# A change to a kernel

A Trainium2 kernel in raw Bass. Each change is traced through the code before it is run; then its result is given, and at the end why.

## The inputs

From the reference program:

~~~python
kernel_name = 'mk_xattn_seq_d2_seqx_r8_d05f78'
~~~

The reference program's inputs, by name, type and shape:

~~~text
x: float32 [16, 256, 160]
ctx_2048: float32 [16, 64, 256]
fside_S_0: float32 [256]
L0_xattn_W_q: float32 [160, 160]
L0_xattn_W_k: float32 [256, 160]
L0_xattn_W_v: float32 [256, 160]
L0_xattn_W_k_ip: float32 [256, 160]
L0_xattn_W_v_ip: float32 [256, 160]
L0_xattn_W_out: float32 [160, 160]
L0_xattn_b_out: float32 [160]
L1_xattn_Wq: float32 [160, 160]
L1_xattn_Wk: float32 [160, 256]
L1_xattn_Wv: float32 [160, 256]
L1_xattn_Wk_ip: float32 [160, 256]
L1_xattn_Wv_ip: float32 [160, 256]
L1_xattn_Wo: float32 [160, 160]
L1_xattn_bo: float32 [160]
~~~

## The kernel

This version passes the check below. Parts that the changes do not touch are left out, as marked.

~~~python
from contextlib import ExitStack
import numpy as np
import concourse.bass as bass
from concourse import mybir
F32 = mybir.dt.float32
BF16 = mybir.dt.bfloat16
ALU = mybir.AluOpType
ACT = mybir.ActivationFunctionType
AX_X = mybir.AxisListType.X
B, S, C, E, T = 16, 256, 160, 256, 64
H, D = 20, 8
N_IP = 4
PAIRS, R = H // 2, 2 * D
HC = C // 2
HP = PAIRS // 2
ROWS = B * S
NT = (T - N_IP, T)
# ... lines 18 to 23 left out
KR = 16 * len(Q_PARTS)
KM = KR + 4
V_COLS, NUM0, SUM0, QUAD0, VW_COLS = 16, 16, 24, 26, 32
KE = 2
IP_ROW = 32
Z1 = IP_ROW + H * N_IP
STEPS_UNROLLED = 4
N_G = 2 * B
C_ID, C_KHH, C_MV0, C_MV1, C_MHH0, C_MHH1, C_QSEL, C_MVH, C_ONE, C_END = np.cumsum(
    [0, 128, 2, 16, 16, 2, 2, VW_COLS, 2 * H, 128]).tolist()
def constants():
# ... lines 35 to 38 left out
    for layer, (mv, mhh) in enumerate(((C_MV0, C_MHH0), (C_MV1, C_MHH1))):
# ... lines 40 to 45 left out
    for half in range(2):
        for ch in range(HC):
            c[ch, C_MVH + half * H + (half * HC + ch) // D] = 1
    c[:, C_ONE:C_ONE + 128] = 1
    rows = np.zeros((2, 4, 128), np.float32)
    for layer in range(2):
        for part in range(2):
            for hh in range(2):
                rows[layer, 2 * part + hh, hh * NT[layer]:(hh + 1) * NT[layer]] = 1
    bf16 = mybir.dt.np(BF16)
    return c, rows.astype(bf16), np.eye(128).astype(bf16)
class At:
    def __init__(self, base, i=None):
        self.base, self.i = base, i
    def n(self, mul=1, add=0):
        v = self.base * mul + add
        return v if self.i is None else self.i * (STEPS_UNROLLED * mul) + v
    def block(self, mul=1, add=0):
        v = self.base // 2 * mul + add
        return v if self.i is None else self.i * (STEPS_UNROLLED // 2 * mul) + v
    def plus(self, k):
        return At(self.base + k, self.i)
    @property
    def layer(self):
        return self.base // B
def need(eng, sem, n):
    if not isinstance(n, int) or n > 0:
        eng.wait_ge(sem, n)
# ... lines 74 to 124 stand in the diff
            else:
                continue
            f = (w, t + d, k)
            order.append((t, f))
            plan[f] = bank, last.get(bank)
            last[bank] = f
    return order, plan
def xattn_kernel(nc, xT, ctxT, ctx0, ctx1, side, WQ, WK, WKIP, WV, WVIP, WO0, WREM, WOP, WO1, BO,
                 consts, ones_rows, ident16, outT):
    order, plan = bank_users()
    with ExitStack() as stack:
        def sb(name, shape, dt=F32):
            return stack.enter_context(nc.sbuf_tensor(name, shape, dt))
        def sem(name):
            return stack.enter_context(nc.semaphore(name))
        cst = sb("cst", [128, C_END])
        id16 = sb("id16", [128, 128], BF16)
        wq = [sb(f"wq{n}", [HC, 2, C]) for n in range(2)]
        wk = [sb(f"wk{n}", [128, KE, C]) for n in range(2)]
        wkip, wvip = sb("wkip", [128, KE, C]), sb("wvip", [128, KE, C])
        wv1 = sb("wv1", [128, KE, C])
        wo0 = sb("wo0", [128, C])
        wrem = sb("wrem", [Z1, C])
        wop = sb("wop", [HC, 2, C])
        wo1 = sb("wo1", [HC, 2, C])
# ... lines 150 to 153 left out
        kt = [sb(f"kt{n}", [HC, 2, B, T]) for n in range(2)]
# ... lines 155 to 158 left out
        qp = sb("qp", [HC, 3, 2, 2 * S], BF16)
        qr = sb("qr", [HC, 2 * S])
        kmk = sb("kmk", [HC, 2, 2, 128])
        kp = sb("kp", [HC, 3, 2, 2, 128], BF16)
        krem = sb("krem", [HC, 2, 2, 128])
# ... lines 164 to 167 left out
        mt = sb("mt", [4 * PAIRS, 2, S], BF16)
# ... lines 169 to 174 left out
        cw = sb("cw", [128, 2, KE, M2[0] + T + C])
        cw1 = sb("cw1", [128, 2, KE, M2[1]])
        vpb = sb("vpb", [HC, 2, 2, Z1])
        wz = sb("wz", [Z1, 2, C])
# ... lines 179 to 182 left out
        zt = sb("zt", [128, 2, S])
        e40 = sb("e40", [128, 8, 2 * H])
        e160 = sb("e160", [128, 3, 2 * H, N_IP])
        ps = stack.enter_context(nc.psum_tensor("ps", [128, 8, 512], F32))
        w_in, rest_in = sem("w_in"), sem("rest_in")
# ... lines 188 to 191 left out
        setup_ps, setup_sb, inv_step, simw_made = sem("setup_ps"), sem("setup_sb"), sem("inv_step"), sem("simw_made")
        q_ps, q_h, q_r, q_m, q_l = (sem(f"q_{n}") for n in ("ps", "h", "r", "m", "l"))
        k_mask, k_h, k_r, k_m, k_l = (sem(f"k_{n}") for n in ("mask", "h", "r", "m", "l"))
# ... lines 195 to 197 left out
        sc_ps, red_done, m_hi, m_lo, mt_ps, mt_sb = (
            sem(n) for n in ("sc_ps", "red_done", "m_hi", "m_lo", "mt_ps", "mt_sb"))
        st_ps, exp_done, u_ps, w_done, core_done = (sem(n) for n in ("st_ps", "exp_done", "u_ps", "w_done", "core_done"))
        vk_ps, v_made, sim_made, gram_made, simv_made = (
            sem(n) for n in ("vk_ps", "v_made", "sim_made", "gram_made", "simv_made"))
        vpb_made, vw_ps, wz_made = sem("vpb_made"), sem("vw_ps"), sem("wz_made")
        ot_sb, ot_ps, r_made, stat_made, z_made = (sem(n) for n in ("ot_sb", "ot_ps", "r_made", "stat_made", "z_made"))
# ... lines 205 to 207 left out
        pool_chain, act_chain = sem("pool_chain"), sem("act_chain")
        zt_ps, zt_sb, y_ps, y_sb, out_done = (sem(n) for n in ("zt_ps", "zt_sb", "y_ps", "y_sb", "out_done"))
        ident = cst[:, C_ID:C_ID + 128]
        def stats(lo, hi):
            return stat[:, :, :, lo:hi].rearrange("p t a c -> p (t a) c")
        def by_head(ap):
            return ap.rearrange("p (a h) -> p a h", h=2)
        def consumed(f, a):
            what, k = f[0], f[2]
            if what == "u":
                return w_done, a.n(5, k + 1)
            if what == "q":
                return q_r, a.n(1, 1)
            if what == "ot":
                return z_made, a.n(2, k + 1)
            if what == "sc":
                return red_done, a.n(6, 6 if k == 4 else k + 1)
            if what == "vk":
                return (gram_made if a.layer == 0 else v_made), a.n(1, 1)
            return {"mt": mt_sb, "zt": zt_sb, "vw": wz_made, "y": y_sb}[what], a.n(1, 1)
        def bank_of(what, a, k):
            return plan[what, a.base, k][0]
        def claim_bank(pe, what, a, k):
            if a.i is None:
                bank, before = plan[what, a.base, k]
                if before:
                    pe.wait_ge(*consumed(before, At(before[1])))
                return bank
            bank, before = plan[what, a.base + STEPS_UNROLLED, k]
            pe.wait_ge(*consumed(before, At(before[1] - STEPS_UNROLLED, a.i)))
            assert bank == plan[what, a.base, k][0]
            return bank
        def run(steps, stages, before_loop=None):
            def body(t):
                for what, d, k in stages_of(steps, t.base):
                    stages[what](t.plus(d), k)
            def program(eng):
                t = FIRST_STEP
                while t <= LAST_STEP:
                    if t in LOOPS:
                        if before_loop:
                            before_loop(t)
                        with eng.Fori(0, LOOPS[t]) as i:
                            for u in range(STEPS_UNROLLED):
                                body(At(t + u, i))
                        t += STEPS_UNROLLED * LOOPS[t]
                    else:
# ... lines 255 to 260 stand in the diff
            sp.dma_start(x[:, :, 0:2 * S], xT[:, :, 0:2 * S]).then_inc(x_in[0], 16)
            sp.dma_start(wq[0][:, :, :], WQ[0]).then_inc(w_in, 16)
            sp.dma_start(cst[:, :], consts).then_inc(w_in, 16)
            sp.dma_start(wvip[:, :, :], WVIP).then_inc(kv_in[1], 16)
            for n in range(2):
                for slot in range(2):
                    for b2 in range(2):
                        sp.dma_start(ks[n][KR:KM, slot, :, b2, :],
                                     ones_rows[n].unsqueeze(1).broadcast_to([4, PAIRS, 128])).then_inc(rows_in, 16)
            for n in range(2):
                sp.dma_start(cw[:, n, :, M2[0] + T:], WV[0]).then_inc(rest_in, 16)
            sp.dma_start(id16[:, :], ident16).then_inc(rest_in, 16)
            sp.dma_start(x[:, :, 2 * S:4 * S], xT[:, :, 2 * S:4 * S]).then_inc(x_in[1], 16)
            sp.dma_start(wk[1][:, :, :], WK[1]).then_inc(rest_in, 16)
            sp.dma_start(wop[:, :, :], WOP).then_inc(rest_in, 16)
            sp.dma_start(wrem[:, :], WREM).then_inc(rest_in, 16)
# ... lines 277 to 281 left out
            sp.dma_start(wv1[:, :, :], WV[1]).then_inc(rest_in, 16)
            sp.dma_start(x[:, :, 4 * S:], xT[:, :, 4 * S:]).then_inc(x_in[2], 16)
            def load_context(a, _):
                n = a.base % 2
                dst, src, first = ((cw[:, n, :, 0:M2[0] + T], ctx0, 0) if a.layer == 0
                                   else (cw1[:, n, :, :], ctx1, B))
                batch = fixed(sp, a.n(1, -first))
                need(sp, vk_ps, a.n(1, -1))
                sp.dma_start(dst, src[bass.ds(batch, 1)].rearrange("o p k t -> (o p) k t")).then_inc(cw_in[n], 16)
            def store(a, _):
                c = fixed(sp, a.n(S, -ROWS))
                sp.wait_ge(y_sb, a.n(1, 1))
                sp.dma_start(outT[:, :, bass.ds(c, S)], x[:, :, bass.ds(c, S)]).then_inc(out_done, 16)
            def stack_keys(a, _):
                sp.wait_ge(k_l, a.block(1, 1))
                slot = a.base // 2 % 2
                for j, part in enumerate(K_PARTS):
                    sp.dma_start(ks[a.layer][16 * j:16 * j + 16, slot, :, :, :], kp[:, part]).then_inc(k_stacked, 16)
            def stack_queries(a, _):
                sp.wait_ge(q_l, a.n(1, 1))
                slot = a.base // 2 % 2
                for j, part in enumerate(Q_PARTS):
                    sp.dma_start(qs[16 * j:16 * j + 16, slot, :, :], qp[:, part]).then_inc(q_stacked, 16)
            def stack_maxima(a, _):
                sp.wait_ge(mt_sb, a.n(1, 1))
                slot, b2 = a.base // 2 % 2, a.base % 2
                sp.dma_start(qs[KR:KM, slot, :, b2 * S:(b2 + 1) * S], mt[:, b2, :]).then_inc(m_stacked[b2], 16)
            run(SP_STEP, {"cwd": load_context, "outd": store, "kd": stack_keys, "qd": stack_queries,
                          "mtd": stack_maxima})(sp)
            sp.wait_ge(out_done, 16 * B)
        @block.tensor
        def _(pe):
            def accumulate(out, pairs_, sem_=None, **kw):
                for n, (l, r) in enumerate(pairs_):
                    last = nc.tensor.matmul(out, l, r, start=(n == 0), stop=(n == len(pairs_) - 1), **kw)
                if sem_ is not None:
                    last.then_inc(sem_, 1)
# ... lines 319 to 333 left out
            def setup(a, _):
# ... lines 335 to 337 left out
                pe.wait_ge(w_in, 32)
# ... lines 339 to 341 left out
            def keys1(a, _):
                pe.wait_ge(setup_sb, 8)
# ... lines 344 to 346 left out
            def q(a, _):
                half, lay = a.base % 2, a.layer
                if lay == 0:
                    if a.base == 0:
                        pe.wait_ge(w_in, 32)
                        pe.wait_ge(x_in[0], 16)
                    elif a.base == 2:
                        pe.wait_ge(x_in[1], 16)
                    elif a.base == 4:
                        pe.wait_ge(x_in[2], 16)
                else:
                    pe.wait_ge(y_sb, a.block(2, 2 - B))
                bank = claim_bank(pe, "q", a, 0)
                rows = bass.ds(a.block(2 * S, -lay * ROWS), 2 * S)
                accumulate(ps[0:HC, bank, :], [(wq[lay][:, h, half * HC:(half + 1) * HC], x[:, h, rows])
                                               for h in range(2)], q_ps)
            def sc(a, f):
                slot, b2 = a.base // 2 % 2, a.base % 2
                if f == 0:
                    pe.wait_ge(q_stacked, a.block(16 * len(Q_PARTS), 16 * len(Q_PARTS)))
                    pe.wait_ge(k_stacked, a.block(16 * len(K_PARTS), 16 * len(K_PARTS)))
                bank = claim_bank(pe, "sc", a, f)
                units = [(f // 2, 4 * (f % 2) + n) for n in range(4)] if f < 4 else [(n // 2, 8 + n % 2) for n in range(4)]
                for n, (tile, pair) in enumerate(units):
                    c = b2 * S + tile * 128
                    last = nc.tensor.matmul(ps[:, bank, n * 128:(n + 1) * 128], qs[0:KR, slot, pair, c:c + 128],
                                            ks[a.layer][0:KR, slot, pair, b2, :], start=True, stop=True)
                last.then_inc(sc_ps, 1)
            def mt_(a, _):
                pe.wait_ge(m_lo, a.n(1, 1))
                if a.base == 0:
# ... lines 378 to 384 stand in the diff
                slot, b2, m = a.base // 2 % 2, a.base % 2, M2[a.layer]
                if c == 0:
                    pe.wait_ge(m_stacked[b2], a.block(16, 16))
                    if a.base in (0, B):
                        pe.wait_ge(rows_in, 16 * 8)
                if a.base == 0 and c == 0:
                    pe.wait_ge(setup_sb, 12)
                need(pe, exp_done, a.n(5, c - 1))
                for n in range(2):
                    pair = 2 * c + n
                    last = nc.tensor.matmul(ps[0:m, 2 + (a.base + c) % 2, n * S:(n + 1) * S],
                                            ks[a.layer][0:KM, slot, pair, b2, 0:m],
                                            qs[0:KM, slot, pair, b2 * S:(b2 + 1) * S], start=True, stop=True)
                last.then_inc(st_ps, 1)
            def u(a, c):
# ... lines 400 to 402 left out
                need(pe, w_done, a.n(5, c - 1))
                nc.tensor.matmul(ps[0:M2[0], 4 + (a.base + c) % 2, :], gram[:, a.base % 2, :],
                                 pt[0:M2[0], a.base % 2, 2 * c:2 * c + 2, :].rearrange("p a b -> p (a b)"),
                                 start=True, stop=True).then_inc(u_ps, 1)
            def out_of(pair):
                j, grp = pair % 4, pair // 4
                return ps[32 * j:32 * j + VW_COLS, 6 + grp // 2, (grp % 2) * S:(grp % 2 + 1) * S]
            def group(grp):
                return range(4 * grp, min(4 * grp + 4, PAIRS))
            def pv(a, grp):
                if grp == 0:
                    need(pe, ot_sb, a.n(1, 0))
                    if a.base == 0:
                        pe.wait_ge(setup_sb, 12)
                    pe.wait_ge(v_made if a.layer else simv_made, a.n(1, 1))
                    if a.base in (0, B):
                        pe.wait_ge(vsum, 4)
                pe.wait_ge(exp_done, a.n(5, (2, 4, 5)[grp]))
                m = M2[a.layer]
                for pair in group(grp):
                    last = nc.tensor.matmul(out_of(pair), vb[a.layer][:, a.base % 2, pair, :],
                                            pt[0:m, a.base % 2, pair, :], start=(grp != 1),
                                            stop=(a.layer == 1), skip_group_check=True)
                if grp == 2 and a.layer == 1:
                    last.then_inc(core_done, 1)
            def quad(a, grp):
                pe.wait_ge(w_done, a.n(5, (2, 4, 5)[grp]))
                for pair in group(grp):
                    last = nc.tensor.matmul(out_of(pair), cst[0:M2[0], C_QSEL:C_QSEL + VW_COLS],
                                            wt[:, a.base % 2, pair, :], start=False, stop=True, skip_group_check=True)
                if grp == 2:
                    last.then_inc(core_done, 1)
            def vk(a, _):
                n = a.base % 2
                pe.wait_ge(cw_in[n], a.block(16, 16))
                if a.base in (0, B):
                    pe.wait_ge(rest_in, 16 * 12)
# ... lines 440 to 453 stand in the diff
                for grp in range(3):
                    p = 32 * len(group(grp))
                    last = nc.tensor.transpose(ps[:, bank, grp * 128:grp * 128 + p],
                                               ots[0:p, grp, tile * 128:(tile + 1) * 128], cst[0:p, C_ID:C_ID + p])
                last.then_inc(ot_ps, 1)
            def zt_(a, _):
                if a.layer == 0:
                    pe.wait_ge(ip_z, a.n(1, 1))
                pe.wait_ge(z_made, a.n(2, 2))
                bank = claim_bank(pe, "zt", a, 0)
                for tile in range(2):
                    for h, (lo, hi) in enumerate(((0, 128), (128, C + H * N_IP)) if a.layer == 0 else ((0, HC), (HC, C))):
                        last = nc.tensor.transpose(ps[0:hi - lo, bank, h * S + tile * 128:h * S + (tile + 1) * 128],
                                                   z[:, a.base % 2, tile, lo:hi], ident)
                last.then_inc(zt_ps, 1)
            def y(a, _):
                pe.wait_ge(zt_sb, a.n(1, 1))
                if a.layer == 0:
                    pe.wait_ge(wz_made, a.n(1, 1))
                bank = claim_bank(pe, "y", a, 0)
                for mh in range(2):
                    cols = slice(mh * HC, (mh + 1) * HC)
                    if a.layer == 0:
                        ops = [(wo0[:, cols], zt[:, 0, :]), (wz[:, a.base % 2, cols], zt[0:Z1, 1, :])]
                    else:
                        ops = [(wo1[:, h, cols], zt[0:HC, h, :]) for h in range(2)]
# ... lines 480 to 486 stand in the diff
        @block.scalar
        def _(act):
            nc.scalar.preload_act_table_set("natural_log_exp_and_others")
            for n in range(2):
                cols = slice(n * 8 * T, (n + 1) * 8 * T)
                act.dma_start(ca[:, :, cols], ctxT[:, :, cols]).then_inc(c_in[n], 16)
# ... lines 493 to 495 left out
            def keep_keys(layer, n, first):
                for half in range(2):
                    act.wait_ge(setup_ps, first + half)
                    nc.scalar.copy(kt[layer][:, half, 8 * n:8 * n + 8, 0:NT[layer]],
                                   ps[0:HC, 2 + 2 * half + n, :].rearrange("p (b t) -> p b t", t=T)[:, :, 0:NT[layer]]
                                   ).then_inc(setup_sb, 1)
            keep_keys(0, 0, 1)
            act.wait_ge(setup_ps, 4)
            for half in range(2):
                nc.scalar.copy(kt[0][:, half, :, T - N_IP:],
                               ps[0:HC, 6, half * 64:(half + 1) * 64].rearrange("p (b t) -> p b t", t=N_IP)).then_inc(setup_sb, 1)
            def setup(a, _):
                keep_keys(0, 1, 5)
                act.wait_ge(setup_ps, 9)
                nc.scalar.copy(vipt[:, :, :, :].rearrange("p h b t -> p (h b t)"), ps[0:HC, 7, 0:128]).then_inc(setup_sb, 1)
                nc.scalar.copy(inv[:, 0, :], ps[:, 7, 128:192]).then_inc(setup_sb, 1)
            def iplen(a, _):
# ... lines 513 to 516 left out
            def keys1(a, _):
                for n in range(2):
                    keep_keys(1, n, 10 + 2 * n)
            def otev(a, _):
# ... lines 521 to 523 left out
                nc.scalar.copy(ots[0:64, 2, :], ps[0:64, 7, 0:S]).then_inc(ot_sb, 1)
            def qh(a, _):
                half = a.base % 2
                act.wait_ge(q_ps, a.n(1, 1))
                need(act, q_stacked, a.block(16 * len(Q_PARTS), 0))
                nc.scalar.copy(qp[:, 0, half, :], ps[0:HC, bank_of("q", a, 0), :]).then_inc(q_h, 1)
            def qm(a, _):
                act.wait_ge(q_r, a.n(1, 1))
                nc.scalar.copy(qp[:, 1, a.base % 2, :], qr[:, :]).then_inc(q_m, 1)
            def kh(a, _):
                act.wait_ge(k_mask, a.block(1, 1))
                need(act, k_stacked, a.block(16 * len(K_PARTS), 0))
                nc.scalar.copy(kp[:, 0, :, :, :].rearrange("p a b c -> p (a b c)"), kmk[:, :, :, :].rearrange("p a b c -> p (a b c)")).then_inc(k_h, 1)
            def km(a, _):
                act.wait_ge(k_r, a.block(1, 1))
                nc.scalar.copy(kp[:, 1, :, :, :].rearrange("p a b c -> p (a b c)"), krem[:, :, :, :].rearrange("p a b c -> p (a b c)")).then_inc(k_m, 1)
            def exp(a, c):
                m = M2[a.layer]
                act.wait_ge(st_ps, a.n(5, c + 1))
                if c == 0:
                    need(act, core_done, a.n(1, -1))
                nc.scalar.activation(pt[0:m, a.base % 2, 2 * c:2 * c + 2, :].rearrange("p a b -> p (a b)"),
                                     ps[0:m, 2 + (a.base + c) % 2, :], ACT.Exp, scale=SCALE).then_inc(exp_done, 1)
            def rsq(a, _):
                act.wait_ge(ip_q2, a.n(1, 1))
                nc.scalar.activation(e40[:, 2, :], e40[:, 1, :], ACT.Ln).then_inc(act_chain, 1)
                act.wait_ge(act_chain, a.n(1, 2))
                nc.scalar.activation(e40[:, 3, :], e40[:, 2, :], ACT.Exp, scale=-0.5).then_inc(ip_rsq, 1)
            def ipe(a, _):
                act.wait_ge(ip_less, a.n(1, 1))
                nc.scalar.activation(e160[:, 2, :, :], e160[:, 1, :, :], ACT.Exp).then_inc(ip_exp, 1)
# ... lines 555 to 561 stand in the diff
                bank = bank_of("zt", a, 0)
                if a.layer == 0:
                    nc.scalar.copy(zt[:, 0, :], ps[:, bank, 0:S])
                    nc.scalar.copy(zt[0:Z1, 1, :], ps[0:Z1, bank, S:2 * S]).then_inc(zt_sb, 1)
                else:
                    nc.scalar.copy(zt[0:HC, :, :], ps[0:HC, bank, :].rearrange("p (a b) -> p a b", a=2)).then_inc(zt_sb, 1)
            run(ACT_STEP, {"otev": otev, "qh": qh, "qm": qm, "kh": kh, "km": km, "exp": exp, "rsq": rsq, "ipe": ipe,
                           "mtev": mtev, "ztev": ztev, "setup": setup, "iplen": iplen, "keys1": keys1})(act)
        @block.vector
        def _(dve):
            for n in range(2):
                nc.vector.memset(vb[n][:, :, :, :], 0.0).then_inc(zeroed, 1)
            nc.vector.memset(vpb[:, :, :, 0:IP_ROW], 0.0).then_inc(zeroed, 1)
            dve.wait_ge(c_in[0], 32)
            dve.wait_ge(c_in[1], 16)
            ipc = ca[:, :, :].rearrange("p k (b t) -> p k b t", t=T)[:, :, :, T - N_IP:]
            for e in range(KE):
                last = nc.vector.tensor_tensor(ipsq[:, e, :].rearrange("p (b t) -> p b t", t=N_IP), ipc[:, e], ipc[:, e], ALU.mult)
            last.then_inc(sq_made, 1)
            dve.wait_ge(w_in, 32)
            dve.wait_ge(zeroed, 3)
            for n, col in ((0, C_MHH0), (1, C_MHH1)):
                for ring in range(2):
                    nc.vector.tensor_copy(vb[n][:, ring, :, SUM0:SUM0 + 2],
                                          cst[0:M2[n], col:col + 2].unsqueeze(1).broadcast_to([M2[n], PAIRS, 2])).then_inc(vsum, 1)
            def qr_(a, _):
                half = a.base % 2
                dve.wait_ge(q_h, a.n(1, 1))
                need(dve, q_l, a.n(1, 0))
                nc.vector.tensor_tensor(qr[:, :], ps[0:HC, bank_of("q", a, 0), :], qp[:, 0, half, :],
                                        ALU.subtract).then_inc(q_r, 1)
            def w(a, c):
# ... lines 594 to 597 left out
                nc.vector.tensor_tensor(wt[:, r, 2 * c:2 * c + 2, :].rearrange("p a b -> p (a b)"),
                                        ps[0:M2[0], 4 + (a.base + c) % 2, :],
                                        pt[0:M2[0], r, 2 * c:2 * c + 2, :].rearrange("p a b -> p (a b)"),
                                        ALU.mult).then_inc(w_done, 1)
            def on(a, tile):
                dve.wait_ge(ot_ps, a.n(2, tile + 1))
                o = ps[:, bank_of("ot", a, tile), 0:PAIRS * VW_COLS].rearrange("p (a c) -> p a c", c=VW_COLS)
# ... lines 605 to 612 left out
                nc.vector.tensor_tensor(z[:, a.base % 2, tile, 0:C].rearrange("p (a b c) -> p a b c", b=2, c=D),
                                        o[:, :, 0:R].rearrange("p a (b c) -> p a b c", c=D),
                                        rs[:, tile, :, :].unsqueeze(3).broadcast_to([128, PAIRS, 2, D]),
                                        ALU.mult).then_inc(z_made, 1)
            def red(a, f):
                nt = NT[a.layer]
# ... lines 619 to 629 left out
            def neg(a, _):
# ... lines 631 to 633 left out
                nc.vector.tensor_scalar(mc[:, :, 0, :, :], src, -1.0, None, ALU.mult).then_inc(m_hi, 1)
                dve.wait_ge(m_hi, a.n(1, 1))
                for tile in range(2):
                    last = nc.vector.scalar_tensor_tensor(mc[:, tile, 1, :, :], src[:, tile], -1.0, mc[:, tile, 0, :, :],
                                                          ALU.mult, ALU.subtract)
                last.then_inc(m_lo, 1)
            def ipa(a, _):
                dve.wait_ge(stat_made, a.n(2, 2))
                need(dve, ip_fused, a.n(1, 0))
                nc.vector.scalar_tensor_tensor(by_head(e40[:, 0, :]), stats(8, 10), EPS2, stats(8, 10),
                                               ALU.mult, ALU.mult).then_inc(ip_least, 1)
# ... lines 645 to 648 left out
                nc.vector.tensor_scalar(e40[:, 0, :], e40[:, 1, :], -0.5, None, ALU.mult).then_inc(ip_half, 1)
            def ipm(a, _):
                dve.wait_ge(ip_fused, a.n(1, 1))
                nc.vector.tensor_reduce(e40[:, 7, :], e160[:, 0, :, :], AX_X, ALU.max).then_inc(ip_max, 1)
            def ipr(a, _):
                dve.wait_ge(ip_exp, a.n(1, 1))
                nc.vector.tensor_reduce(e40[:, 5, :], e160[:, 2, :, :], AX_X, ALU.add).then_inc(ip_sum, 1)
                dve.wait_ge(ip_sum, a.n(1, 1))
                nc.vector.reciprocal(e40[:, 6, :], e40[:, 5, :]).then_inc(ip_rec, 1)
            def vprep(a, _):
# ... lines 659 to 665 stand in the diff
                                        ALU.mult).then_inc(v_made, 1)
                if lay:
                    return
                if a.base == 0:
                    dve.wait_ge(simw_made, 1)
                need(dve, simv_made, a.n(1, 0))
                nc.vector.tensor_tensor(sim8[:, :, :], o[:, NT[0]:T].unsqueeze(1).broadcast_to([m, 2, N_IP]),
                                        simw[:, bass.ds(a.n(), 1), :, :].rearrange("p o h n -> p (o h) n"),
                                        ALU.mult).then_inc(sim_made, 1)
                nc.vector.tensor_tensor(gram[:, r, :].rearrange("p (h t) -> p h t", h=2),
                                        o[:, 0:NT[0]].unsqueeze(1).broadcast_to([m, 2, NT[0]]),
                                        cst[0:m, C_MHH0:C_MHH0 + 2].unsqueeze(2).broadcast_to([m, 2, NT[0]]),
                                        ALU.mult).then_inc(gram_made, 1)
                dve.wait_ge(sim_made, a.n(1, 1))
                nc.vector.tensor_copy(vb[0][:, r, :, NUM0:NUM0 + 8],
                                      sim8[:, :, :].rearrange("p a b -> p (a b)").unsqueeze(1).broadcast_to([m, PAIRS, 8])
                                      ).then_inc(simv_made, 1)
# ... lines 683 to 689 stand in the diff
                bank = bank_of("y", a, 0)
                rows = bass.ds(a.n(S, -a.layer * ROWS), S)
                for mh in range(2):
# ... lines 693 to 699 stand in the diff
            tt = nc.gpsimd.tensor_tensor
            def iplen(a, _):
                pool.wait_ge(setup_sb, 8)
                nc.gpsimd.tensor_scalar(inv[:, 0, :], inv[:, 0, :], EPS2, None, ALU.max).then_inc(inv_step, 1)
                pool.wait_ge(inv_step, 2)
                tt(inv[:, 2, :], inv[:, 1, :], inv[:, 1, :], ALU.mult).then_inc(inv_step, 1)
                pool.wait_ge(inv_step, 3)
                tt(inv[:, 2, :], inv[:, 2, :], inv[:, 0, :], ALU.mult).then_inc(inv_step, 1)
                pool.wait_ge(inv_step, 4)
                nc.gpsimd.tensor_scalar(inv[:, 2, :], inv[:, 2, :], -0.5 * SEM_SCALE, 1.5 * SEM_SCALE,
                                        ALU.mult, ALU.add).then_inc(inv_step, 1)
                pool.wait_ge(inv_step, 5)
                tt(inv[:, 3, :], inv[:, 2, :], inv[:, 1, :], ALU.mult).then_inc(inv_step, 1)
                pool.wait_ge(inv_step, 6)
                pool.wait_ge(w_in, 32)
                for hh in range(2):
# ... lines 716 to 755 stand in the diff
            IPC = 7
            def ipb(a, _):
                pool.wait_ge(ip_half, a.n(1, 1))
                pool.wait_ge(ip_rsq, a.n(1, 1))
                r, r2, r15 = e40[:, 3, :], e40[:, 4, :], e40[:, 2, :]
                raw = ipraw[:, a.base % 4, :, :, :].rearrange("p t a (h n) -> p (t a h) n", n=N_IP)
                ins = tt(r2, r, r, ALU.mult)
                nc.gpsimd.tensor_scalar(r15, r, 1.5, None, ALU.mult)
                nc.gpsimd.tensor_scalar(e160[:, 1, :, :], raw, SCALE, None, ALU.mult)
                linked(a, IPC, 1, ins)
                linked(a, IPC, 2, tt(r2, r2, e40[:, 0, :], ALU.mult))
                linked(a, IPC, 3, tt(r2, r2, r, ALU.mult))
                linked(a, IPC, 4, tt(r2, r2, r15, ALU.add))
                linked(a, IPC, 5, tt(e160[:, 0, :, :].rearrange("p (a h) n -> p a h n", h=2),
                                     stats(0, 8).rearrange("p a (h n) -> p a h n", h=2),
                                     by_head(r2).unsqueeze(3).broadcast_to([128, 2 * PAIRS, 2, N_IP]), ALU.mult))
                tt(e160[:, 0, :, :], e160[:, 0, :, :], e160[:, 1, :, :], ALU.add).then_inc(ip_fused, 1)
            def ipd(a, _):
                pool.wait_ge(ip_max, a.n(1, 1))
                tt(e160[:, 1, :, :], e160[:, 0, :, :], e40[:, 7, :].unsqueeze(2).broadcast_to([128, 2 * H, N_IP]),
                   ALU.subtract).then_inc(ip_less, 1)
            def ipz(a, _):
# ... lines 778 to 781 left out
                linked(a, IPC, 6, tt(share, share, fside[:, :].unsqueeze(2).broadcast_to([128, 2, H]), ALU.mult))
                need(pool, zt_ps, a.n(1, -1))
                for tile in range(2):
                    ins = tt(z[:, a.base % 2, tile, C:].rearrange("p (a n) -> p a n", n=N_IP), e160[:, 2, tile * H:(tile + 1) * H, :],
                             e40[:, 6, tile * H:(tile + 1) * H].unsqueeze(2).broadcast_to([128, H, N_IP]), ALU.mult)
# ... lines 787 to 790 left out
            def vpb_(a, _):
                if a.base == 0:
                    pool.wait_ge(zeroed, 3)
                need(pool, vw_ps, a.n(1, -1))
                for half in range(2):
                    last = tt(vpb[:, a.base % 2, half, IP_ROW:].rearrange("p (h n) -> p h n", n=N_IP),
                              vipt[:, half, bass.ds(a.n(), 1), :].broadcast_to([HC, H, N_IP]),
# ... lines 798 to 804 stand in the diff
           L1_xattn_Wo, L1_xattn_bo):
    import concourse.bacc as bacc
    from concourse.bass_utils import run_bass_kernel_spmd
    def tiles(w, p):
        w = np.asarray(w)
        return w.reshape(-1, p, w.shape[1]).transpose(1, 0, 2)
    perm = np.arange(C).reshape(HP, 2, R).transpose(1, 2, 0).ravel()
    wq0, wq1 = np.asarray(L0_xattn_W_q)[:, perm], np.asarray(L1_xattn_Wq).T[:, perm]
    wk0, wk1 = np.asarray(L0_xattn_W_k)[:, perm], np.asarray(L1_xattn_Wk).T[:, perm]
    ctx = np.asarray(ctx_2048).transpose(0, 2, 1).reshape(B, KE, 128, T).transpose(0, 2, 1, 3)
    text = ctx[..., :NT[0]]
    wo = np.asarray(L0_xattn_W_out)
    wrem = np.zeros((Z1, C), np.float32)
    wrem[:C - 128] = wo[128:]
    consts, ones_rows, ident16 = constants()
    data = {
        "xT": np.asarray(x).reshape(ROWS, 2, HC).transpose(2, 1, 0),
        "ctxT": ctx.transpose(1, 2, 0, 3).reshape(128, KE, B * T),
        "ctx0": np.concatenate([text, text, ctx], axis=3),
        "ctx1": np.concatenate([ctx, ctx], axis=3),
        "side": np.asarray(fside_S_0).reshape(2, 128).T,
# ... lines 826 to 828 left out
        "WV": np.stack([tiles(L0_xattn_W_v, 128), tiles(np.asarray(L1_xattn_Wv).T, 128)]),
# ... lines 830 to 849 left out
~~~

## The check

Each version is built for the chip and then run in the instruction-level simulator with its race detector on. The run must end, and the outputs must be finite and agree with the reference within bounds. A version can fail by a data race, a semaphore race, a deadlock, NaN or inf, wrong values, a read of memory that it has not written, or a refusal by the build. The simulator fills memory that was never written with NaN and refuses most reads of bytes that still belong to an earlier tile.

## Change 1, to the kernel above

~~~diff
--- before.py
+++ after.py
@@ -74,51 +74,64 @@
 def fixed(eng, v):
     return v if isinstance(v, int) else eng.snap(v)
 PE_STEP = [
-    [("st", 0, 0), ("st", 0, 1), ("y", -2, 0), ("u", 0, 0), ("st", 0, 2), ("q", 3, 0), ("setup", 3, 0), ("u", 0, 1),
-     ("sc", 1, 0), ("st", 0, 3), ("sc", 1, 1), ("u", 0, 2), ("pv", 0, 0), ("sc", 1, 2), ("st", 0, 4), ("quad", 0, 0),
-     ("sc", 1, 3), ("u", 0, 3), ("sc", 1, 4), ("ot", -1, 0), ("u", 0, 4), ("pv", 0, 1), ("ot", -1, 1), ("keys1", 1, 0),
-     ("vk", 1, 0), ("vw", -1, 0), ("mt", 1, 0), ("quad", 0, 1), ("zt", -1, 0), ("pv", 0, 2), ("quad", 0, 2)],
-    [("st", 0, 0), ("st", 0, 1), ("sc", 1, 0), ("sc", 1, 1), ("ot", -1, 0), ("ot", -1, 1), ("st", 0, 2), ("sc", 1, 2),
-     ("sc", 1, 3), ("st", 0, 3), ("vk", 1, 0), ("q", 3, 0), ("st", 0, 4), ("sc", 1, 4), ("pv", 0, 0), ("mt", 1, 0),
-     ("y", -2, 0), ("vw", -1, 0), ("pv", 0, 1), ("zt", -1, 0), ("pv", 0, 2)]]
+    [("sc", 1, 0), ("sc", 1, 1), ("sc", 1, 2), ("sc", 1, 3), ("sc", 1, 4), ("mt", 1, 0), ("q", 3, 0), ("vk", 1, 0),
+     ("setup", 2, 0), ("keys1", 2, 0)],
+    [("st", 0, 0), ("st", 0, 1), ("q", 3, 0), ("ot", -1, 0), ("u", 0, 0), ("st", 0, 2), ("vk", 1, 0),
+     ("ot", -1, 1), ("u", 0, 1), ("sc", 1, 0), ("st", 0, 3), ("u", 0, 2), ("sc", 1, 1), ("pv", 0, 0), ("st", 0, 4),
+     ("zt", -2, 0), ("vw", -1, 0), ("u", 0, 3), ("sc", 1, 2), ("quad", 0, 0), ("sc", 1, 3), ("u", 0, 4),
+     ("sc", 1, 4), ("pv", 0, 1), ("y", -2, 0), ("mt", 1, 0), ("quad", 0, 1), ("pv", 0, 2), ("quad", 0, 2)],
+    [("st", 0, 0), ("st", 0, 1), ("sc", 1, 0), ("sc", 1, 1), ("st", 0, 2), ("q", 3, 0), ("sc", 1, 2), ("sc", 1, 3),
+     ("ot", -1, 0), ("st", 0, 3), ("ot", -1, 1), ("pv", 0, 0), ("zt", -2, 0), ("sc", 1, 4), ("st", 0, 4),
+     ("vk", 1, 0), ("pv", 0, 1), ("mt", 1, 0), ("vw", -1, 0), ("y", -2, 0), ("pv", 0, 2)]]
 ACT_STEP = [
-    [("exp", 0, 0), ("exp", 0, 1), ("qh", 3, 0), ("kh", 3, 0), ("exp", 0, 2), ("qm", 3, 0), ("exp", 0, 3), ("km", 3, 0),
-     ("setup", 3, 0), ("iplen", 2, 0), ("exp", 0, 4), ("rsq", -1, 0), ("keys1", 1, 0), ("ipe", -1, 0), ("mtev", 1, 0),
-     ("ztev", -1, 0), ("otev", 0, 0)],
-    [("exp", 0, 0), ("exp", 0, 1), ("rsq", -1, 0), ("ipe", -1, 0), ("exp", 0, 2), ("kh", 3, 0), ("exp", 0, 3), ("qh", 3, 0),
-     ("exp", 0, 4), ("qm", 3, 0), ("km", 3, 0), ("mtev", 1, 0), ("ztev", -1, 0), ("otev", 0, 0)]]
+    [("mtev", 1, 0), ("kh", 3, 0), ("km", 3, 0), ("qh", 3, 0), ("qm", 3, 0), ("setup", 2, 0), ("iplen", 2, 0),
+     ("keys1", 2, 0)],
+    [("exp", 0, 0), ("exp", 0, 1), ("ipe", -2, 0), ("qh", 3, 0), ("exp", 0, 2), ("qm", 3, 0), ("exp", 0, 3),
+     ("kh", 3, 0), ("exp", 0, 4), ("ztev", -2, 0), ("rsq", -1, 0), ("km", 3, 0), ("mtev", 1, 0), ("otev", 0, 0)],
+    [("exp", 0, 0), ("exp", 0, 1), ("ipe", -2, 0), ("exp", 0, 2), ("qh", 3, 0), ("exp", 0, 3), ("qm", 3, 0),
+     ("exp", 0, 4), ("ztev", -2, 0), ("kh", 3, 0), ("km", 3, 0), ("mtev", 1, 0), ("rsq", -1, 0), ("otev", 0, 0)]]
 DVE_STEP = [
-    [("ysb", -2, 0), ("w", 0, 0), ("qr", 3, 0), ("w", 0, 1), ("red", 1, 0), ("red", 1, 1), ("w", 0, 2), ("red", 1, 2),
-     ("red", 1, 3), ("w", 0, 3), ("red", 1, 4), ("neg", 1, 0), ("on", -1, 0), ("w", 0, 4), ("on", -1, 1), ("vprep", 1, 0),
-     ("ipa", -1, 0), ("wz", -1, 0), ("ipm", -1, 0), ("ipr", -1, 0)],
-    [("red", 1, 0), ("red", 1, 1), ("on", -1, 0), ("on", -1, 1), ("ipa", -1, 0), ("red", 1, 2), ("red", 1, 3),
-     ("ipm", -1, 0), ("vprep", 1, 0), ("qr", 3, 0), ("red", 1, 4), ("neg", 1, 0), ("ipr", -1, 0), ("ysb", -2, 0), ("wz", -1, 0)]]
+    [("red", 1, 0), ("red", 1, 1), ("red", 1, 2), ("red", 1, 3), ("red", 1, 4), ("neg", 1, 0), ("kr", 3, 0),
+     ("kl", 3, 0), ("qr", 3, 0), ("ql", 3, 0), ("kmask", 4, 0), ("vprep", 1, 0)],
+    [("ipm", -2, 0), ("on", -1, 0), ("qr", 3, 0), ("w", 0, 0), ("on", -1, 1), ("ipr", -2, 0), ("vprep", 1, 0),
+     ("w", 0, 1), ("red", 1, 0), ("ipa", -1, 0), ("w", 0, 2), ("red", 1, 1), ("wz", -1, 0), ("red", 1, 2),
+     ("w", 0, 3), ("red", 1, 3), ("w", 0, 4), ("red", 1, 4), ("neg", 1, 0), ("ysb", -2, 0)],
+    [("ipm", -2, 0), ("red", 1, 0), ("red", 1, 1), ("ipr", -2, 0), ("qr", 3, 0), ("red", 1, 2), ("red", 1, 3),
+     ("on", -1, 0), ("on", -1, 1), ("ipa", -1, 0), ("red", 1, 4), ("neg", 1, 0), ("vprep", 1, 0), ("wz", -1, 0),
+     ("ysb", -2, 0)]]
 POOL_STEP = [
-    [("ql", 3, 0), ("kr", 3, 0), ("kl", 3, 0), ("iplen", 2, 0), ("vpb", -1, 0), ("ipb", -1, 0), ("ipd", -1, 0),
-     ("ipz", -1, 0), ("kmask", 4, 0)],
-    [("ipb", -1, 0), ("ipd", -1, 0), ("kr", 3, 0), ("vpb", -1, 0), ("ipz", -1, 0), ("ql", 3, 0), ("kl", 3, 0), ("kmask", 4, 0)]]
-SP_STEP = [[("cwd", 2, 0), ("qd", 3, 0), ("mtd", 1, 0), ("kd", 3, 0), ("outd", -2, 0)],
-           [("cwd", 2, 0), ("outd", -2, 0), ("mtd", 1, 0), ("qd", 3, 0), ("kd", 3, 0)]]
+    [("iplen", 2, 0)],
+    [("ipd", -2, 0), ("ipz", -2, 0), ("ql", 3, 0), ("kr", 3, 0), ("ipb", -1, 0), ("vpb", -1, 0), ("kl", 3, 0),
+     ("kmask", 4, 0)],
+    [("ipd", -2, 0), ("ipz", -2, 0), ("ql", 3, 0), ("kr", 3, 0), ("ipb", -1, 0), ("vpb", -1, 0), ("kl", 3, 0),
+     ("kmask", 4, 0)]]
+SP_STEP = [
+    [("cwd", 2, 0), ("qd", 3, 0), ("mtd", 1, 0), ("kd", 3, 0)],
+    [("qd", 3, 0), ("cwd", 2, 0), ("mtd", 1, 0), ("kd", 3, 0), ("outd", -2, 0)],
+    [("qd", 3, 0), ("cwd", 2, 0), ("mtd", 1, 0), ("kd", 3, 0), ("outd", -2, 0)]]
 FILLS = ("q", "ot", "sc", "vk", "mt", "zt", "vw", "y")
+SMALL_FILLS, SMALL0 = ("vk", "vw", "mt"), 256
 SHARED_BANKS = ((0, 1), (0, 1, 4, 5))
 LAYER0_ONLY = ("u", "quad", "vw", "w", "wz", "rsq", "ipe", "ipr", "ipa", "ipb", "ipm", "ipd", "vpb", "ipz")
 LAYER1_ONLY = ("outd",)
 BY_BLOCK = ("kh", "km", "kmask", "kr", "kl", "kd")
 ONCE = ("setup", "iplen", "keys1")
 FIRST_STEP, LAST_STEP = -4, N_G + 1
-LOOPS = {3: 2, B + 2: 2}
+LOOPS = {4: 2, B + 2: 2}
 def present(what, g):
     if not 0 <= g < N_G or (what in BY_BLOCK and g % 2) or (what == "qd" and g % 2 == 0) or (what in ONCE and g):
         return False
     return not ((what in LAYER0_ONLY and g >= B) or (what in LAYER1_ONLY and g < B))
 def stages_of(steps, t):
-    return [(w, d, k) for w, d, k in steps[t >= B] if present(w, t + d)]
+    return [(w, d, k) for w, d, k in steps[0 if t < 0 else 1 if t < B else 2] if present(w, t + d)]
 def bank_users():
     order, plan, last, turn = [], {}, {}, 0
     for t in range(FIRST_STEP, LAST_STEP + 1):
         banks = SHARED_BANKS[t >= B]
         for w, d, k in stages_of(PE_STEP, t):
-            if w in FILLS:
+            if w in SMALL_FILLS:
+                bank = 7
+            elif w in FILLS:
                 bank, turn = banks[turn % len(banks)], turn + 1
             elif w == "u":
                 bank = 4 + (t + d + k) % 2
@@ -255,6 +268,42 @@
                         body(At(t))
                         t += 1
             return program
+        def splits(eng, tt):
+            def kmask(a, _):
+                lay, nt = a.layer, NT[a.layer]
+                if a.base == 0:
+                    eng.wait_ge(w_in, 32)
+                    eng.wait_ge(setup_sb, 4)
+                elif a.base == 2:
+                    eng.wait_ge(setup_sb, 6)
+                elif a.base == B:
+                    eng.wait_ge(setup_sb, 12)
+                need(eng, k_l, a.block(1, 0))
+                bs = bass.ds(a.n(1, -lay * B), 2)
+                mask = cst[0:HC, C_KHH:C_KHH + 2].unsqueeze(1).unsqueeze(3)
+                for half in range(2):
+                    out = kmk[:, half, :, :]
+                    last = tt(out[:, :, 0:2 * nt].rearrange("p b (h t) -> p b h t", h=2),
+                              kt[lay][:, half, bs, 0:nt].unsqueeze(2).broadcast_to([HC, 2, 2, nt]),
+                              mask.broadcast_to([HC, 2, 2, nt]), ALU.mult)
+                    if lay == 0:
+                        last = tt(out[:, :, 2 * nt:].rearrange("p b (h t) -> p b h t", h=2),
+                                  kt[0][:, half, bs, nt:T].unsqueeze(2).broadcast_to([HC, 2, 2, N_IP]),
+                                  mask.broadcast_to([HC, 2, 2, N_IP]), ALU.mult)
+                last.then_inc(k_mask, 1)
+            def flat(ap):
+                return ap.rearrange("p a b c -> p (a b c)")
+            def kr(a, _):
+                eng.wait_ge(k_h, a.block(1, 1))
+                tt(flat(krem[:, :, :, :]), flat(kmk[:, :, :, :]), flat(kp[:, 0, :, :, :]), ALU.subtract).then_inc(k_r, 1)
+            def kl(a, _):
+                eng.wait_ge(k_m, a.block(1, 1))
+                tt(flat(kp[:, 2, :, :, :]), flat(krem[:, :, :, :]), flat(kp[:, 1, :, :, :]), ALU.subtract).then_inc(k_l, 1)
+            def ql(a, _):
+                half = a.base % 2
+                eng.wait_ge(q_m, a.n(1, 1))
+                tt(qp[:, 2, half, :], qr[:, :], qp[:, 1, half, :], ALU.subtract).then_inc(q_l, 1)
+            return {"kmask": kmask, "kr": kr, "kl": kl, "ql": ql}
         block = stack.enter_context(nc.Block())
         @block.sync
         def _(sp):
@@ -378,7 +427,7 @@
                     pe.wait_ge(rest_in, 16 * 12)
                 bank = claim_bank(pe, "mt", a, 0)
                 for tile in range(2):
-                    last = nc.tensor.matmul(ps[0:4 * PAIRS, bank, tile * 128:(tile + 1) * 128],
+                    last = nc.tensor.matmul(ps[0:4 * PAIRS, bank, SMALL0 + tile * 128:SMALL0 + (tile + 1) * 128],
                                             mc[:, tile].rearrange("p a b c -> p (a b c)"), id16[:, :], start=True, stop=True)
                 last.then_inc(mt_ps, 1)
             def st(a, c):
@@ -440,14 +489,14 @@
                 bank = claim_bank(pe, "vk", a, 0)
                 m = M2[a.layer]
                 if a.layer == 0:
-                    accumulate(ps[0:m, bank, 0:T + C], [(cw[:, n, e, 0:m], cw[:, n, e, m:m + T + C])
+                    accumulate(ps[0:m, bank, SMALL0:SMALL0 + T + C], [(cw[:, n, e, 0:m], cw[:, n, e, m:m + T + C])
                                                         for e in range(KE)], vk_ps)
                 else:
-                    accumulate(ps[0:m, bank, 0:C], [(cw1[:, n, e, :], wv1[:, e, :]) for e in range(KE)], vk_ps)
+                    accumulate(ps[0:m, bank, SMALL0:SMALL0 + C], [(cw1[:, n, e, :], wv1[:, e, :]) for e in range(KE)], vk_ps)
             def vw(a, _):
                 pe.wait_ge(vpb_made, a.n(1, 1))
                 bank = claim_bank(pe, "vw", a, 0)
-                accumulate(ps[0:Z1, bank, 0:C], [(vpb[:, a.base % 2, h, :], wop[:, h, :]) for h in range(2)], vw_ps)
+                accumulate(ps[0:Z1, bank, SMALL0:SMALL0 + C], [(vpb[:, a.base % 2, h, :], wop[:, h, :]) for h in range(2)], vw_ps)
             def ot(a, tile):
                 pe.wait_ge(ot_sb, a.n(1, 1))
                 bank = claim_bank(pe, "ot", a, tile)
@@ -480,7 +529,7 @@
                     accumulate(ps[0:HC, bank, mh * S:(mh + 1) * S], ops, y_ps if mh else None)
             def settle(t):
                 last = {plan[f][0]: f for step, f in order if step < t}
-                for bank in SHARED_BANKS[t >= B]:
+                for bank in SHARED_BANKS[t >= B] + (7,):
                     pe.wait_ge(*consumed(last[bank], At(last[bank][1])))
             run(PE_STEP, {"q": q, "sc": sc, "mt": mt_, "st": st, "u": u, "pv": pv, "quad": quad, "vk": vk, "vw": vw,
                           "ot": ot, "zt": zt_, "y": y, "setup": setup, "keys1": keys1}, settle)(pe)
@@ -555,7 +604,7 @@
             def mtev(a, _):
                 act.wait_ge(mt_ps, a.n(1, 1))
                 need(act, m_stacked[a.base % 2], a.block(16, 0))
-                nc.scalar.copy(mt[:, a.base % 2, :], ps[0:4 * PAIRS, bank_of("mt", a, 0), 0:S]).then_inc(mt_sb, 1)
+                nc.scalar.copy(mt[:, a.base % 2, :], ps[0:4 * PAIRS, bank_of("mt", a, 0), SMALL0:]).then_inc(mt_sb, 1)
             def ztev(a, _):
                 act.wait_ge(zt_ps, a.n(1, 1))
                 need(act, y_ps, a.n(1, 0))
@@ -659,7 +708,7 @@
                 m, r, lay = M2[a.layer], a.base % 2, a.layer
                 dve.wait_ge(vk_ps, a.n(1, 1))
                 need(dve, core_done, a.n(1, -1))
-                o = ps[0:m, bank_of("vk", a, 0), :]
+                o = ps[0:m, bank_of("vk", a, 0), SMALL0:]
                 mv, v0 = (C_MV1, 0) if lay else (C_MV0, T)
                 nc.vector.tensor_tensor(vb[lay][:, r, :, 0:R], o[:, v0:v0 + C].rearrange("p (a c) -> p a c", c=R),
                                         cst[0:m, mv:mv + R].unsqueeze(1).broadcast_to([m, PAIRS, R]),
@@ -683,7 +732,7 @@
             def wz_(a, _):
                 dve.wait_ge(vw_ps, a.n(1, 1))
                 need(dve, y_ps, a.n(1, -1))
-                nc.vector.tensor_tensor(wz[:, a.base % 2, :], ps[0:Z1, bank_of("vw", a, 0), 0:C], wrem[:, :],
+                nc.vector.tensor_tensor(wz[:, a.base % 2, :], ps[0:Z1, bank_of("vw", a, 0), SMALL0:SMALL0 + C], wrem[:, :],
                                         ALU.add).then_inc(wz_made, 1)
             def ysb(a, _):
                 dve.wait_ge(y_ps, a.n(1, 1))
@@ -693,7 +742,7 @@
                     last = nc.vector.scalar_tensor_tensor(x[:, mh, rows], ps[0:HC, bank, mh * S:(mh + 1) * S],
                                                           bo[:, a.layer, mh:mh + 1], x[:, mh, rows], ALU.add, ALU.add)
                 last.then_inc(y_sb, 1)
-            run(DVE_STEP, {"qr": qr_, "w": w, "on": on, "red": red, "neg": neg, "ipa": ipa, "ipm": ipm, "ipr": ipr, "vprep": vprep,
+            run(DVE_STEP, {**splits(dve, nc.vector.tensor_tensor), "qr": qr_, "w": w, "on": on, "red": red, "neg": neg, "ipa": ipa, "ipm": ipm, "ipr": ipr, "vprep": vprep,
                            "wz": wz_, "ysb": ysb})(dve)
         @block.gpsimd
         def _(pool):
@@ -716,40 +765,6 @@
                     last = nc.gpsimd.tensor_scalar(simw[:, :, hh, :], inv[0:M2[0], 3, :].rearrange("p (b n) -> p b n", n=N_IP),
                                                    cst[0:M2[0], C_MHH0 + hh:C_MHH0 + hh + 1], None, ALU.mult)
                 last.then_inc(simw_made, 1)
-            def kmask(a, _):
-                lay, nt = a.layer, NT[a.layer]
-                if a.base == 0:
-                    pool.wait_ge(w_in, 32)
-                    pool.wait_ge(setup_sb, 4)
-                elif a.base == 2:
-                    pool.wait_ge(setup_sb, 6)
-                elif a.base == B:
-                    pool.wait_ge(setup_sb, 12)
-                need(pool, k_l, a.block(1, 0))
-                bs = bass.ds(a.n(1, -lay * B), 2)
-                mask = cst[0:HC, C_KHH:C_KHH + 2].unsqueeze(1).unsqueeze(3)
-                for half in range(2):
-                    out = kmk[:, half, :, :]
-                    last = tt(out[:, :, 0:2 * nt].rearrange("p b (h t) -> p b h t", h=2),
-                              kt[lay][:, half, bs, 0:nt].unsqueeze(2).broadcast_to([HC, 2, 2, nt]),
-                              mask.broadcast_to([HC, 2, 2, nt]), ALU.mult)
-                    if lay == 0:
-                        last = tt(out[:, :, 2 * nt:].rearrange("p b (h t) -> p b h t", h=2),
-                                  kt[0][:, half, bs, nt:T].unsqueeze(2).broadcast_to([HC, 2, 2, N_IP]),
-                                  mask.broadcast_to([HC, 2, 2, N_IP]), ALU.mult)
-                last.then_inc(k_mask, 1)
-            def flat(ap):
-                return ap.rearrange("p a b c -> p (a b c)")
-            def kr(a, _):
-                pool.wait_ge(k_h, a.block(1, 1))
-                tt(flat(krem[:, :, :, :]), flat(kmk[:, :, :, :]), flat(kp[:, 0, :, :, :]), ALU.subtract).then_inc(k_r, 1)
-            def kl(a, _):
-                pool.wait_ge(k_m, a.block(1, 1))
-                tt(flat(kp[:, 2, :, :, :]), flat(krem[:, :, :, :]), flat(kp[:, 1, :, :, :]), ALU.subtract).then_inc(k_l, 1)
-            def ql(a, _):
-                half = a.base % 2
-                pool.wait_ge(q_m, a.n(1, 1))
-                tt(qp[:, 2, half, :], qr[:, :], qp[:, 1, half, :], ALU.subtract).then_inc(q_l, 1)
             def linked(a, per, k, ins):
                 ins.then_inc(pool_chain, 1)
                 pool.wait_ge(pool_chain, a.n(per, k))
@@ -798,7 +813,7 @@
                               cst[0:HC, C_MVH + half * H:C_MVH + (half + 1) * H].unsqueeze(2).broadcast_to([HC, H, N_IP]),
                               ALU.mult)
                 last.then_inc(vpb_made, 1)
-            run(POOL_STEP, {"kmask": kmask, "kr": kr, "kl": kl, "ql": ql, "ipb": ipb, "ipd": ipd,
+            run(POOL_STEP, {**splits(pool, tt), "ipb": ipb, "ipd": ipd,
                             "ipz": ipz, "vpb": vpb_, "iplen": iplen})(pool)
 def kernel(x, ctx_2048, fside_S_0, L0_xattn_W_q, L0_xattn_W_k, L0_xattn_W_v, L0_xattn_W_k_ip, L0_xattn_W_v_ip,
            L0_xattn_W_out, L0_xattn_b_out, L1_xattn_Wq, L1_xattn_Wk, L1_xattn_Wv, L1_xattn_Wk_ip, L1_xattn_Wv_ip,
~~~

### Trace

1. Hunks in order.
- Step lists: each engine gets a third list for `t < 0`; stages are reordered; `zt`, `ztev`, `ipe`, `ipm`, `ipr`, `ipd`, `ipz` move to offset -2; PE and ACT `setup`, `keys1` move to offset 2. `kr`, `kl`, `ql`, `kmask` run on DVE for `t < 0`.
- `SMALL_FILLS, SMALL0 = ("vk", "vw", "mt"), 256`; `LOOPS` starts at 4 in place of 3; `stages_of` picks among three lists; `bank_users` gives the small fills bank 7.
- `splits(eng, tt)`: the four Pool stages with the engine as a parameter; `kmk`, `krem`, `kp`, `qp`, `k_*`, `q_l`.
- `mt_`, `vk`, `vw` write bank 7 from column 256; `settle` adds bank 7.
- `mtev`, `vprep`, `wz_` read from column 256.
- DVE and Pool `run` take `splits`; the Pool copies are removed with the same waits carried over.

2. Sizes. T + C = 224, so `vk` ends at column 480 of 512; `mt` fills 256..512, and `SMALL0:` is 256 = S wide. DVE `tensor_tensor` on `kmk`, `kp`, `krem`, `qr` has SBUF inputs all starting at partition 0. All legal.

3. Other users of bank 7. `out_of(pair)` gives bank `6 + grp // 2`: group 2 (pairs 8, 9) writes `ps[0:64, 7, 0:S]`, by `pv(.,2)` and `quad(.,2)`. ACT `otev` reads `ps[0:64, 7, 0:S]`. ACT `setup` reads `ps[0:HC, 7, 0:128]` and `ps[:, 7, 128:192]`. None of these is in `plan`, so `claim_bank` does not wait on them. The Trainium skill, page "PSUM — Partial Sum Buffer", states that two engines on one bank and quadrant collide even on disjoint columns, read against read included. So columns 256 onward do not separate the small fills from these users; semaphores must.

4. Prologue, PE. t=-3: `q(0)`. t=-2: `q(1)`, `setup(0)`, `keys1(0)`. t=-1: `sc(0,0..4)`, `mt(0)`, `q(2)`, `vk(0)`. Does `mt(0)` overlap ACT's `setup` reads of bank 7? `keys1` begins with `pe.wait_ge(setup_sb, 8)`: 2 + 2 from the opening copies, 2 from `keep_keys(0, 1, 5)`, 2 from the bank 7 copies, total 8. PE passes it before `mt(0)`, which closes this. `vk(0)` claims after `mt(0)` through `mt_sb >= 1`.

5. Prologue deadlock? `sc(0,0)` needs `q_stacked` and `k_stacked` for block 0. DVE t=-4: `kmask(0)` (`setup_sb >= 4`, before ACT's `run`). t=-3: ACT `kh`, `km`, `qh`, `qm`; DVE `kr`, `kl`, `qr`, `ql`; the two chains interleave in the same order. t=-2: DVE `qr(1)`, `ql(1)`, `kmask(2)` waiting `setup_sb >= 6`; ACT `qh(1)`, `qm(1)`, `setup`. ACT `iplen` needs Pool `iplen`, which needs `setup_sb >= 8`, given just before. t=-1: DVE `red` five times, `neg`; ACT `mtev(0)`, `kh(2)` (`k_mask >= 2`, given at t=-2). No cycle appears. The bodies of `setup`, `iplen`, `red` are partly left out.

6. Hand-over DVE to Pool. DVE increments `q_l` for 0, 1, 2 and `k_l`, `k_mask` for blocks 0, 1. Pool's first `ql(3)` waits `q_m >= 4`, behind `qr(3)`, which needs `q_l >= 3`. Pool's `kmask(4)` at t=0 needs `k_l >= 2`, the last DVE increment. Pool's `kr(4)` waits `k_h >= 3`, behind that `kmask`. Increments from the two engines stay in one chain.

7. Bank 7 at t=0, PE order: `vk(1)`, ..., `pv(0,0)`, ..., `pv(0,1)`, `mt(1)`, `quad(0,1)`, `pv(0,2)`, `quad(0,2)`.
- `vk(1)` waits `gram_made >= 1`. `sim8`'s read precedes the `gram` op in DVE's FIFO, so the reads of `vk(0)` are covered.
- `mt(1)` claims after `vk(1)` (no `vw(-1)`): `gram_made >= 2`. Closed.
- `mt(1)` increments `mt_ps` to 2. It writes partitions 0..39 of bank 7, quadrants 0 and 1.

8. After `mt(1)`. ACT's list for 0 ≤ t < B ends `("km", 3, 0), ("mtev", 1, 0), ("otev", 0, 0)`. `mtev(1)` waits `mt_ps >= 2` and `need(act, m_stacked[1], a.block(16, 0))`, which is 0 and skipped. It then reads `ps[0:40, 7, 256:512]`. PE meanwhile runs `quad(0,1)` (bank 6) after `w_done >= 4`, then `pv(0,2)`. Does `pv(0,2)` wait for that read? Its only wait for `grp == 2` is `pe.wait_ge(exp_done, a.n(5, 5))`. `exp(0,4)` stands before `mtev(1)` in ACT's queue, so `exp_done >= 5` says nothing of `mtev(1)`. `w_done >= 4` comes from DVE `w(0,3)`, which depends on `u(0,3)` and `exp`, all earlier than `mt(1)`. `quad(0,2)` waits `w_done >= 5`, also earlier. `pv` and `quad` are printed in full and call no `claim_bank` and no wait on `mt_sb`. So PE's writes to `ps[0:64, 7, 0:256]` and ACT's read of `ps[0:40, 7, 256:512]` share bank 7, quadrants 0 and 1, with nothing ordering them. Both are released by the end of `mt(1)`: eight short matmuls of `quad` and `pv` groups at most against one ACT copy. This recurs at every step, in both loops, and in layer 1 (`mt`, `vw`, `y`, `pv(0,2)`), where `y` waits `zt_sb` from `ztev`, which precedes `mtev` on ACT.

9. Next step's `vk`. At t=1, `vk(2)` claims after `mt(1)`: `mt_sb >= 2`. `otev(0)` comes after `mtev(1)` on ACT and reads bank 7, columns 0..256. PE runs `ot(0,0)` before `vk(2)`, and `ot` opens with `pe.wait_ge(ot_sb, a.n(1, 1))`, which closes this one. In layer 1 `ot(-1, .)` also precedes `vk`.

10. Accumulation bits. `pv(.,2)` has `start=True`, and `quad(.,2)` follows directly with `start=False`; no small fill lies between them, so no first matmul clears an open group in bank 7. The two-matmul groups of `vk` and `vw` are issued back to back. Values are unaffected on this count.

11. Loops. Period check for banks 0, 1 in layer 0: per step `q`, two `ot`, five `sc`, `zt`, `y` = 10 fills, even. Layer 1: 10 fills a step, 40 per four steps, divisible by 4 banks. The `assert` holds. Loop 4..11 reaches `kmask(14)` at most, so bases 0, 2, 4 of `q` (t ≤ 1) and base 16 lie outside it. Loop 18..25 has `zt(-2)` from base 16, all layer 1. `LAST_STEP` = 33 still covers `zt(31)` and `y(31)`. `z` has two slots: `on(t-1)` and `zt(t-2)` have different parity; part of `on`'s waits is left out.

12. Weighing. No build refusal and no deadlock shows in the prologue. The first fault is step 8: at t=0, `pv(0,2)` and `quad(0,2)` write bank 7 while `mtev(1)` may read the same bank and quadrants, with no semaphore between them on any schedule. The columns are disjoint, so a detector working on bytes alone could let it through, which leaves some chance of passing. The forecast is a PSUM bank conflict reported as a data race.

Verdict before the run: it fails with a data race (chance of passing: 22 in 100).

### Result

The version failed with a data race.

~~~text
PsumBankConflict: PSUM bank conflict (core 0): Activation READ(ps) and the earlier PE WRITE(ps) both use PSUM bank 7, partitions 0-31, and nothing orders them: the earlier instruction is PE instruction #116 and engine Activation is only synchronized with PE instructions through #109.
Prior Instruction I-664 :  PE Matmult wait:S[w_done]>=5 out=[dt.float32@ps_set+3584:[[4096, 32], [1, 256]]] in=[dt.float32@wt_set+2048:[[5120, 120], [1, 256]], dt.float32@cst_set+166:[[366, 120], [1, 32]]] start_tensor_calc=False stop_tensor_calc=True tile_size=(128, 32) tile_position=(0, 0) 
Current Instruction I-3611 : ACT TensorCopy wait:S[mt_ps]>=2 out=[dt.bfloat16@mt_set+256:[[512, 40], [1, 256]]] in=[dt.float32@ps_set+3840:[[4096, 40], [1, 256]]]  update:S[mt_sb]++1
~~~

## Trying a fix

Step 8 found it: `quad(0,2)` is PE #116, `mtev(1)` the reader, synchronized through #109. `pv(.,2)` must wait for that read; `mt(32)` does not exist. At t=16 `vw(15)` follows `mt(17)`, so `pv(16,2)` also needs `wz_made >= 16`. Reordering `vw` would deadlock through `rsq(15)`.

~~~diff
--- before.py
+++ after.py
@@ -468,4 +468,9 @@
                         pe.wait_ge(vsum, 4)
                 pe.wait_ge(exp_done, a.n(5, (2, 4, 5)[grp]))
+                if grp == 2:
+                    if a.base < N_G - 1:
+                        pe.wait_ge(mt_sb, a.n(1, 2))
+                    if a.base == B:
+                        pe.wait_ge(wz_made, B)
                 m = M2[a.layer]
                 for pair in group(grp):
~~~

`mt_sb >= t+2` puts `mtev(t+1)` before `pv(t,2)`, and `quad(t,2)` follows in PE order. `mt(t+1)` is issued earlier in both lists, and nothing printed ahead of `mtev` on ACT needs `pv(t,2)`, so no deadlock should arise. Step 31 is exempt, and both special bases lie outside the loops. The remaining risk is a later fault in the moved stages or the hand-over, partly behind left-out lines; passing is more likely than not. Chance of passing: 73 in 100.

The patched version passed the check.

The run confirms that the patched order builds, ends and passes the race detector; the patched version was not run on a chip. It cures the fault and gives up the overlap of `mtev(t+1)` with `pv(t,2)` and `quad(t,2)`. The `wz_made` wait was not tested alone. "Reordering `vw` would deadlock" holds for putting it before `mt(17)`. In the layer 0 list alone, moving `mt` behind `quad(0,2)` could serve instead of the `mt_sb` wait; that was not run.

## Why change 1 failed

The deciding rule is in the message and in the Trainium skill, page "PSUM — Partial Sum Buffer": two engines on one bank and quadrant collide even on disjoint columns. On a chip an overlap raises `PSUM_COLLISION` (status 1004) and the reader mostly gets wrong data (not run). Before the change all three small fills rotated through `SHARED_BANKS`, outside bank 7, so the fixed addresses of `out_of` needed no order against their readers.

The trace in hindsight. Step 8 decided it. Its "recurs at every step" is false for this pair: at t=16 `vw(15)` claims after `mt(17)` through `mt_sb` before `pv(16,2)`, and at t=31 no `mt(32)` exists; it recurs at t=0..30 except 16. The trace missed the pair at t=16: DVE `wz(15)` reads bank 7, and the nearest wait before `pv(16,2)`, in `y(14)`, asks only for `wz_made >= 15`. No run reported that pair. The doubt in step 12 about a detector "working on bytes alone" is settled: the message reports by bank and partitions. Step 5 ("ACT `iplen` needs Pool `iplen`") and step 8's account of what `w(0,3)` depends on rested on left-out lines.

To carry over. When a matmul output is moved into free columns of a PSUM bank already in use, list every writer and reader of that bank and quadrant, including those with fixed addresses outside the bank plan. Find a semaphore wait, direct or through a chain of waits and queue order, between each pair on different engines, also at the steps where one phase hands over to the next; disjoint columns do not separate them.
